# A change to a kernel

A Trainium2 kernel in Tile for eight cores. Each change is traced through the code before it is run; then its result is given, and at the end why.

## The inputs

From the reference program:

~~~python
kernel_name = 'mk_adaln_d1_jaxref_r8_d33931'
~~~

The reference program's inputs, by name, type and shape, before any split over the cores:

~~~text
L0_attn_x: bfloat16 [2, 1024, 256]
L0_attn_weight_qkv: bfloat16 [3072, 256]
L0_attn_weight_proj: bfloat16 [256, 2048]
L0_ffn_SU_ug: bfloat16 [256]
L0_ffn_SU_dp: bfloat16 [1024]
L0_ffn_Wscale_ug: bfloat16 [2048]
L0_ffn_Wscale_dp: bfloat16 [256]
L0_ffn_W_up: bfloat16 [1024, 256]
L0_ffn_W_gate: bfloat16 [1024, 256]
L0_ffn_W_down: bfloat16 [256, 1024]
L0_c: bfloat16 [2, 256]
L0_wmod: bfloat16 [256, 1536]
~~~

## The kernel

This version passes the check below. Lines that stand in the diff are not repeated here, as marked.

~~~python
# ... lines 1 to 3 stand in the diff
from concourse import mybir
BF = mybir.dt.bfloat16
F32 = mybir.dt.float32
# ... lines 7 to 19 stand in the diff
        "L0_ffn_W_gate": (all8, None),
        "L0_ffn_W_down": (all8, None),
    }
def _hadamard(n):
    h = np.ones((1, 1), np.float32)
    while h.shape[0] < n:
# ... lines 26 to 32 stand in the diff
    sel = np.zeros((128, 4, 128), np.float32)
    for r in range(8):
# ... lines 35 to 368 stand in the diff
~~~

## The check

Each version is built for the chip and then run in the instruction-level simulator with its race detector on. The run must end, and the outputs must be finite and agree with the reference within bounds. A version can fail by a data race, a semaphore race, a deadlock, NaN or inf, wrong values, a read of memory that it has not written, or a refusal by the build. The simulator fills memory that was never written with NaN and refuses most reads of bytes that still belong to an earlier tile. Tile gives a tile its slot at its first write; tiles of one tag take their slots in the order in which the code first writes them, while other ready work may be reordered; a deadlock over slots is found when the kernel is built.

## Change 1, to the kernel above

~~~diff
--- before.py
+++ after.py
@@ -1,3 +1,4 @@
+import contextlib
 import numpy as np
 import ml_dtypes
 import concourse.bass as bass
@@ -7,13 +8,13 @@
 ALU = mybir.AluOpType
 ACTF = mybir.ActivationFunctionType
 G8 = [list(range(8))]
-D = 128
 SCALE = 1.0 / float(np.sqrt(128.0))
 def input_shard_spec():
     all8 = ("core_a", "core_b", "hbm")
     grp = ("core_b", "hbm")
     return {
         "L0_attn_x": ("core_a", None, None),
+        "L0_c": ("core_a", None),
         "L0_attn_weight_qkv": (grp, None),
         "L0_attn_weight_proj": (None, grp),
         "L0_ffn_W_up": (all8, None),
@@ -26,7 +27,6 @@
         h = np.block([[h, h], [h, -h]])
     return h
 def _consts():
-    ident = np.eye(128, dtype=np.float32)
     had = _hadamard(128)
     k = np.arange(128)
     mask = np.where(k[None, :] >= k[:, None], 3.0e38, 0.0).astype(np.float32)
@@ -35,334 +35,431 @@
         for p in range(16):
             for blk in range(4):
                 sel[r * 16 + p, blk, (r // 4) * 64 + blk * 16 + p] = 1.0
-    return np.concatenate([ident, had, -had, mask, sel.reshape(128, 512)], axis=1).astype(ml_dtypes.bfloat16)
+    return np.concatenate([mask, had, -had, sel.reshape(128, 512)], axis=1).astype(ml_dtypes.bfloat16)
 def kernel(tc, ins, outs):
     nc = tc.nc
-    x = ins["L0_attn_x"]
     out = outs[0]
+    iddram = nc.inline_tensor(np.eye(128, dtype=np.float32).astype(ml_dtypes.bfloat16), name="kident")
     cdram = nc.inline_tensor(_consts(), name="kconsts")
-    import contextlib
-    es = contextlib.ExitStack()
-    with es:
+    with contextlib.ExitStack() as es:
         cp = es.enter_context(tc.tile_pool(name="const", bufs=1))
         wk = es.enter_context(tc.tile_pool(name="work", bufs=2))
         pp = es.enter_context(tc.tile_pool(name="pp", bufs=4))
-        psS = es.enter_context(tc.psum_pool(name="psS", bufs=2))
-        psO = es.enter_context(tc.psum_pool(name="psO", bufs=1))
+        psS = es.enter_context(tc.psum_pool(name="psS", bufs=3))
+        psO = es.enter_context(tc.psum_pool(name="psO", bufs=3))
         psM = es.enter_context(tc.psum_pool(name="psM", bufs=2))
-        def smallps(name="m"):
-            return psM.tile([128, 512], F32, name=name, tag="m")
+        es.enter_context(tc.manual_schedule())
+        def mps(name="m", dt=F32, w=512):
+            return psM.tile([128, w], dt, name=name, tag="m")
+        def sps(name="s", dt=F32, w=512):
+            return psS.tile([128, w], dt, name=name, tag="s")
+        def ops(name="o", dt=F32, w=258):
+            return psO.tile([128, w], dt, name=name, tag="o")
         xt = cp.tile([128, 8, 256], BF, name="xt")
-        xr = x[0].rearrange("(t p) f -> p t f", p=128)
-        for j in range(4):
-            nc.sync.dma_start(out=xt[:, 2 * j:2 * j + 2, :], in_=xr[:, 2 * j:2 * j + 2, :])
-        kc = cp.tile([128, 1024], BF, name="kc")
-        nc.scalar.dma_start(out=kc[:], in_=cdram[:, :])
-        ident = kc[:, 0:128]
+        xr = ins["L0_attn_x"][0].rearrange("(t p) f -> p t f", p=128)
+        cc2 = cp.tile([128, 2], BF, name="cc2")
+        ident = cp.tile([128, 128], BF, name="ident")
+        wm = cp.tile([128, 2, 1536], BF, name="wm")
+        wmr = ins["L0_wmod"].rearrange("(t p) f -> p t f", p=128)
+        wq = cp.tile([128, 6, 256], BF, name="wq")
+        kc = cp.tile([128, 896], BF, name="kc")
+        mask = kc[:, 0:128]
         had = kc[:, 128:256]
         nhad = kc[:, 256:384]
-        mask = kc[:, 384:512]
-        sel = kc[:, 512:1024].rearrange("p (b t) -> p b t", b=4)
-        wq = cp.tile([128, 6, 256], BF, name="wq")
-        nc.scalar.dma_start(out=wq[:], in_=ins["L0_attn_weight_qkv"].rearrange("(t p) f -> p t f", p=128))
-        wm = cp.tile([128, 2, 1536], BF, name="wm")
-        wmr = ins["L0_wmod"].rearrange("(t p) f -> p t f", p=128)
-        pid = nc.gpsimd.partition_id()
-        rows = cp.tile([24, 128], BF, name="rows")
-        cr = ins["L0_c"]
-        nc.gpsimd.dma_start(out=rows[0:4, :], in_=cr.rearrange("b (t f) -> (b t) f", f=128))
-        bsel = pid // 4
-        crr = cr.rearrange("b (t f) -> (b t) f", f=128)
-        nc.gpsimd.dma_start(out=rows[4:6, :], in_=crr[bass.ds(bsel * 2, 2), :])
-        nc.gpsimd.dma_start(out=wm[:, :, 0:512], in_=wmr[:, :, 0:512])
-        ws = ins["L0_ffn_Wscale_ug"].rearrange("(t f) -> t f", f=128)
-        nc.gpsimd.dma_start(out=rows[6:7, :], in_=ws[bass.ds(pid, 1), :])
-        nc.gpsimd.dma_start(out=rows[7:8, :], in_=ws[bass.ds(pid + 8, 1), :])
-        nc.sync.dma_start(out=rows[8:16, :], in_=ins["L0_ffn_SU_dp"].rearrange("(t f) -> t f", f=128))
-        nc.sync.dma_start(out=rows[16:18, :], in_=ins["L0_ffn_SU_ug"].rearrange("(t f) -> t f", f=128))
-        nc.sync.dma_start(out=rows[18:20, :], in_=ins["L0_ffn_Wscale_dp"].rearrange("(t f) -> t f", f=128))
-        nc.gpsimd.dma_start(out=wm[:, :, 512:1536], in_=wmr[:, :, 512:1536])
+        sel = kc[:, 384:896].rearrange("p (b t) -> p b t", b=4)
+        rows = cp.tile([14, 128], BF, name="rows")
         wug = cp.tile([128, 2, 256], BF, name="wug")
+        wdn = cp.tile([32, 1024], BF, name="wdn")
+        wp = cp.tile([128, 2, 512], BF, name="wp")
+        nc.sync.dma_start(out=xt[:, 0:2, :], in_=xr[:, 0:2, :])
+        nc.sync.dma_start(out=cc2[:], in_=ins["L0_c"][0].rearrange("(t p) -> p t", p=128))
+        nc.sync.dma_start(out=wm[:, :, 0:512], in_=wmr[:, :, 0:512])
+        nc.sync.dma_start(out=ident[:], in_=iddram[:, :])
+        nc.sync.dma_start(out=xt[:, 2:4, :], in_=xr[:, 2:4, :])
+        nc.sync.dma_start(out=wq[:], in_=ins["L0_attn_weight_qkv"].rearrange("(t p) f -> p t f", p=128))
+        nc.sync.dma_start(out=xt[:, 4:8, :], in_=xr[:, 4:8, :])
+        nc.sync.dma_start(out=kc[:], in_=cdram[:, :])
+        nc.sync.dma_start(out=wm[:, :, 512:1536], in_=wmr[:, :, 512:1536])
+        nc.sync.dma_start(out=rows[0:8, :], in_=ins["L0_ffn_SU_dp"].rearrange("(t f) -> t f", f=128))
+        nc.sync.dma_start(out=rows[8:10, :], in_=ins["L0_ffn_SU_ug"].rearrange("(t f) -> t f", f=128))
+        nc.sync.dma_start(out=rows[10:12, :], in_=ins["L0_ffn_Wscale_dp"].rearrange("(t f) -> t f", f=128))
+        pid = nc.sync.partition_id()
+        ws = ins["L0_ffn_Wscale_ug"].rearrange("(u t f) -> u t f", u=2, f=128)
+        nc.sync.dma_start(out=rows[12:14, :], in_=ws[:, bass.ds(pid, 1), :].rearrange("u t f -> (u t) f"))
+        nc.sync.dma_start(out=wp[:], in_=ins["L0_attn_weight_proj"].rearrange("(t p) f -> p t f", p=128))
         nc.sync.dma_start(out=wug[:, 0, :], in_=ins["L0_ffn_W_up"][:, :])
         nc.sync.dma_start(out=wug[:, 1, :], in_=ins["L0_ffn_W_gate"][:, :])
-        wdn = cp.tile([32, 1024], BF, name="wdn")
         nc.sync.dma_start(out=wdn[:], in_=ins["L0_ffn_W_down"][:, :])
-        wp = cp.tile([128, 2, 512], BF, name="wp")
-        nc.sync.dma_start(out=wp[:], in_=ins["L0_attn_weight_proj"].rearrange("(t p) f -> p t f", p=128))
-        nhalf = cp.tile([128, 8], F32, name="nhalf")
-        nc.gpsimd.memset(nhalf[:], -0.5)
-        ones = cp.tile([128, 128], BF, name="ones")
-        nc.vector.memset(ones[:], 1.0)
+        wrm = cp.tile([128, 512], BF, name="wrm")
+        nc.vector.memset(wrm[:], 0.0)
+        tl = cp.tile([128, 1], F32, name="tl")
+        nc.scalar.activation(tl[:], wrm[:, 0:1], ACTF.Tanh)
         vS = cp.tile([128, 8, 130], BF, name="vS")
         nc.vector.memset(vS[:, :, 128:130], 1.0)
-        ps = psM.tile([128, 512], BF, name="rt", tag="m")
-        nc.tensor.transpose(ps[:, 0:20], rows[0:20, :], kc[0:20, 0:20])
-        vec = cp.tile([128, 20], F32, name="vec")
-        nc.vector.tensor_copy(vec[:], ps[:, 0:20])
-        th = cp.tile([128, 6], F32, name="th")
-        nc.scalar.activation(th[:], vec[:, 0:6], ACTF.Tanh, scale=0.5)
-        sc1 = cp.tile([128, 6], F32, name="sc1")
-        nc.vector.scalar_tensor_tensor(sc1[:], th[:], 1.0, vec[:, 0:6], ALU.add, ALU.mult)
-        scT = cp.tile([128, 2, 3], BF, name="scT")
-        nc.vector.tensor_scalar(scT[:].rearrange("p t b -> p b t"), sc1[:].rearrange("p (b t) -> p b t", t=2), 0.5, None, ALU.mult)
-        scB = cp.tile([128, 2, 2, 64], BF, name="scB")
-        nc.gpsimd.tensor_copy(scB[:], scT[:, :, 0:2].unsqueeze(3).broadcast_to([128, 2, 2, 64]))
-        modT = cp.tile([128, 10, 3], F32, name="modT")
-        for part, blks in ((0, range(0, 4)), (1, range(4, 10))):
-            ps = smallps()
-            for n, o in enumerate(blks):
-                for t in range(2):
-                    nc.tensor.matmul(ps[:, 3 * n:3 * n + 3], lhsT=wm[:, t, o * 128:o * 128 + 128], rhs=scT[:, t, :], start=(t == 0), stop=(t == 1))
-            n = len(blks)
-            o0 = blks[0]
-            nc.vector.tensor_copy(modT[:, o0:o0 + n, :], ps[:, 0:3 * n].rearrange("p (o b) -> p o b", b=3))
-            if part == 0:
-                g1a = cp.tile([128, 2], F32, name="g1a")
-                nc.vector.tensor_scalar(g1a[:], modT[:, 2:4, 2], 1.0, None, ALU.add)
-        wqT = cp.tile([128, 2, 768], BF, name="wqT")
-        for t in range(2):
-            ps = psS.tile([128, 1024], BF, name="wt", tag="s")
-            for m in range(6):
-                nc.tensor.transpose(ps[:, m * 128:m * 128 + 128], wq[:, m, t * 128:t * 128 + 128], ident)
-            if t == 0:
-                nc.scalar.copy(wqT[:, t, :], ps[:, 0:768])
-            else:
-                nc.vector.tensor_copy(wqT[:, t, :], ps[:, 0:768])
+        def warm(n, w=512):
+            ps = mps("warm")
+            for _ in range(n):
+                nc.tensor.matmul(ps[:, 0:w], lhsT=wrm[:, 0:128], rhs=wrm[:, 0:w], start=True, stop=True)
+        warm(10)
         stats = cp.tile([128, 8, 6], F32, name="stats")
         mv = cp.tile([128, 8, 2], F32, name="mv")
         rstd = cp.tile([128, 8], F32, name="rstd")
         ve = cp.tile([128, 8], F32, name="ve")
+        nhalf = cp.tile([128, 8], F32, name="nhalf")
+        nc.gpsimd.memset(nhalf[:], -0.5)
+        nmr = cp.tile([128, 8], F32, name="nmr")
         xn = cp.tile([128, 8, 256], BF, name="xn")
         hT = cp.tile([128, 2, 1024], BF, name="hT")
         qT = cp.tile([128, 8, 4, 128], BF, name="qT")
         kT = cp.tile([128, 1024], BF, name="kT")
-        def ln_pair(j):
+        wqT = cp.tile([128, 2, 768], BF, name="wqT")
+        modT = cp.tile([128, 12], F32, name="modT")
+        g1a = cp.tile([128, 2], F32, name="g1a")
+        def ln_stats(j):
             for t in (2 * j, 2 * j + 1):
                 nc.vector.bn_stats(stats[:, t, :], xt[:, t, :])
+            for t in (2 * j, 2 * j + 1):
                 nc.vector.bn_aggr(mv[:, t, :], stats[:, t, :])
             s = slice(2 * j, 2 * j + 2)
             nc.vector.tensor_scalar(ve[:, s], mv[:, s, 1], 1e-5, None, ALU.add)
             nc.gpsimd.tensor_tensor(rstd[:, s], ve[:, s], nhalf[:, s], ALU.pow)
-            for t in (2 * j, 2 * j + 1):
-                nc.vector.tensor_scalar(xn[:, t, :], xt[:, t, :], mv[:, t, 0:1], rstd[:, t:t + 1], ALU.subtract, ALU.mult)
-            ps = psM.tile([128, 2, 256], BF, name="xT", tag="m")
-            for f in range(2):
-                for u in range(2):
-                    nc.tensor.transpose(ps[:, f, u * 128:u * 128 + 128], xn[:, 2 * j + u, f * 128:f * 128 + 128], ident)
-            for f in range(2):
-                dst = hT[:, f, j * 256:j * 256 + 256]
-                if f == 0:
-                    nc.scalar.activation(dst, ps[:, f, :], ACTF.Identity, scale=g1a[:, f:f + 1], bias=modT[:, f, 2:3])
-                else:
-                    nc.vector.tensor_scalar(dst, ps[:, f, :], g1a[:, f:f + 1], modT[:, f, 2:3], ALU.mult, ALU.add)
-        def qkv_half(hf):
+        def ln_norm(j):
+            t0, t1 = 2 * j, 2 * j + 1
+            nc.vector.scalar_tensor_tensor(nmr[:, t1:t1 + 1], mv[:, t1, 0:1], -1.0, rstd[:, t1:t1 + 1], ALU.mult, ALU.mult)
+            nc.scalar.activation(xn[:, t1, :], xt[:, t1, :], ACTF.Identity, scale=rstd[:, t1:t1 + 1], bias=nmr[:, t1:t1 + 1])
+            nc.vector.tensor_scalar(xn[:, t0, :], xt[:, t0, :], mv[:, t0, 0:1], rstd[:, t0:t0 + 1], ALU.subtract, ALU.mult)
+        def ln_transpose(j):
+            ps = mps("xT", BF)
+            for u in range(2):
+                for f in range(2):
+                    nc.tensor.transpose(ps[:, f * 256 + u * 128:f * 256 + u * 128 + 128], xn[:, 2 * j + u, f * 128:f * 128 + 128], ident[:])
+            nc.scalar.activation(hT[:, 0, j * 256:j * 256 + 256], ps[:, 0:256], ACTF.Identity, scale=g1a[:, 0:1], bias=modT[:, 0:1])
+            nc.vector.tensor_scalar(hT[:, 1, j * 256:j * 256 + 256], ps[:, 256:512], g1a[:, 1:2], modT[:, 1:2], ALU.mult, ALU.add)
+        def k_half(hf):
             tok = slice(hf * 512, hf * 512 + 512)
-            ps = psS.tile([128, 1024], F32, name="kv", tag="s")
+            ps = sps("k")
             for t in range(2):
-                nc.tensor.matmul(ps[:, 0:512], lhsT=wqT[:, t, 512:640], rhs=hT[:, t, tok], start=(t == 0), stop=(t == 1))
+                nc.tensor.matmul(ps[:], lhsT=wqT[:, t, 512:640], rhs=hT[:, t, tok], start=(t == 0), stop=(t == 1))
+            nc.vector.tensor_copy(kT[:, tok], ps[:])
+        def q_half(hf, h):
+            tok = slice(hf * 512, hf * 512 + 512)
+            ps = sps("q")
+            for t in range(2):
+                nc.tensor.matmul(ps[:], lhsT=wqT[:, t, h * 128:h * 128 + 128], rhs=hT[:, t, tok], start=(t == 0), stop=(t == 1))
+            dst = qT[:, 4 * hf:4 * hf + 4, h, :]
+            src = ps[:].rearrange("p (b q) -> p b q", b=4)
+            if h % 2 == 0:
+                nc.scalar.copy(dst, src)
+            else:
+                nc.vector.tensor_copy(dst, src)
+        def v_half(hf):
+            ps = sps("v")
             for m in range(4):
                 for t in range(2):
-                    nc.tensor.matmul(ps[:, 512 + m * 128:640 + m * 128], lhsT=hT[:, t, hf * 512 + m * 128:hf * 512 + m * 128 + 128], rhs=wqT[:, t, 640:768], start=(t == 0), stop=(t == 1))
-            nc.vector.tensor_copy(kT[:, tok], ps[:, 0:512])
-            nc.scalar.copy(vS[:, 4 * hf:4 * hf + 4, 0:128], ps[:, 512:1024].rearrange("p (m d) -> p m d", m=4))
-            for pr in range(2):
-                ps = psS.tile([128, 1024], F32, name="q", tag="s")
-                for h in range(2):
-                    for t in range(2):
-                        hh = 2 * pr + h
-                        nc.tensor.matmul(ps[:, h * 512:h * 512 + 512], lhsT=wqT[:, t, hh * 128:hh * 128 + 128], rhs=hT[:, t, tok], start=(t == 0), stop=(t == 1))
-                dst = qT[:, 4 * hf:4 * hf + 4, 2 * pr:2 * pr + 2, :].rearrange("p b h q -> p h b q")
-                src = ps[:].rearrange("p (h b q) -> p h b q", h=2, b=4)
-                if pr == 0:
-                    nc.scalar.copy(dst, src)
-                else:
-                    nc.vector.tensor_copy(dst, src)
-        for j in range(2):
-            ln_pair(j)
-        qkv_half(0)
-        for j in range(2, 4):
-            ln_pair(j)
-        qkv_half(1)
-        dg = cp.tile([128, 2, 128], BF, name="dg")
-        for u in range(2):
-            nc.vector.tensor_scalar(dg[:, u, :], ident, vec[:, 6 + u:7 + u], None, ALU.mult)
-        ps = smallps()
+                    nc.tensor.matmul(ps[:, m * 128:m * 128 + 128], lhsT=hT[:, t, hf * 512 + m * 128:hf * 512 + m * 128 + 128], rhs=wqT[:, t, 640:768], start=(t == 0), stop=(t == 1))
+            nc.scalar.copy(vS[:, 4 * hf:4 * hf + 4, 0:128], ps[:].rearrange("p (m d) -> p m d", m=4))
+        ln_stats(0)
+        ch = cp.tile([128, 2], F32, name="ch")
+        nc.vector.tensor_scalar(ch[:], cc2[:], 0.5, None, ALU.mult)
+        th = cp.tile([128, 2], F32, name="th")
+        nc.scalar.activation(th[:], cc2[:], ACTF.Tanh, scale=0.5)
+        scT = cp.tile([128, 2], BF, name="scT")
+        nc.vector.scalar_tensor_tensor(scT[:], th[:], 1.0, ch[:], ALU.add, ALU.mult)
+        ps = mps("mod1")
+        for o in range(4):
+            for t in range(2):
+                nc.tensor.matmul(ps[:, o:o + 1], lhsT=wm[:, t, o * 128:o * 128 + 128], rhs=scT[:, t:t + 1], start=(t == 0), stop=(t == 1))
+        ln_norm(0)
+        ln_stats(1)
+        nc.vector.tensor_scalar(g1a[:], ps[:, 2:4], 1.0, None, ALU.add)
+        nc.vector.tensor_copy(modT[:, 0:4], ps[:, 0:4])
+        ln_transpose(0)
+        ln_norm(1)
         for t in range(2):
-            for u in range(2):
-                nc.tensor.matmul(ps[:, t * 256 + u * 128:t * 256 + u * 128 + 128], lhsT=wug[:, u, t * 128:t * 128 + 128], rhs=dg[:, u, :], start=True, stop=True)
-        wt1 = cp.tile([128, 2, 256], BF, name="wt1")
-        nc.scalar.copy(wt1[:], ps[:].rearrange("p (t f) -> p t f", t=2))
-        pay = cp.tile([128, 768], BF, name="pay")
-        ps = smallps()
-        for a in range(2):
-            for t in range(2):
-                nc.tensor.matmul(ps[:, a * 256:a * 256 + 256], lhsT=(nhad if a == 1 and t == 1 else had), rhs=wt1[:, t, :], start=(t == 0), stop=(t == 1))
-        for a in range(2):
-            nc.vector.tensor_scalar(pay[:, a * 256:a * 256 + 256], ps[:, a * 256:a * 256 + 256], vec[:, 16 + a:17 + a], 1.0 / 16.0, ALU.mult, ALU.mult)
-        ps = psM.tile([128, 256], BF, name="wdt", tag="m")
-        for b in range(8):
-            nc.tensor.transpose(ps[:, b * 32:b * 32 + 32], wdn[:, b * 128:b * 128 + 128], kc[0:32, 0:32])
-        wd1 = cp.tile([128, 256], BF, name="wd1")
-        nc.scalar.copy(wd1[:], ps[:])
-        ps = smallps()
-        nc.tensor.matmul(ps[:, 0:256], lhsT=had, rhs=wd1[:], start=True, stop=True)
-        bt = [cp.tile([128, 8, 32], F32, name="bt%d" % s) for s in range(4)]
-        nc.scalar.mul(bt[0][:].rearrange("p b o -> p (b o)"), ps[:, 0:256], 1.0 / 64.0)
-        for s in range(3):
-            src = bt[s][:].rearrange("p (a c d) o -> p c a (d o)", c=2, d=1 << s)
-            dst = bt[s + 1][:].rearrange("p (a c d) o -> p c a (d o)", c=2, d=1 << s)
-            nc.vector.tensor_add(dst[:, 0], src[:, 0], src[:, 1])
-            nc.vector.tensor_sub(dst[:, 1], src[:, 0], src[:, 1])
-        nc.vector.tensor_tensor(pay[:, 512:768].rearrange("p (b o) -> p b o", b=8), bt[3][:], vec[:, 8:16].unsqueeze(2).broadcast_to([128, 8, 32]), ALU.mult)
-        wall = cp.tile([128, 8, 768], BF, name="wall")
-        with tc.collective(replica_groups=G8, shared_outs=[wall[:]], sems=1) as cc:
-            (recv,) = cc.sems
-            inc = cc.remote_dma_broadcast_einops(wall[:], pay[:], remote_sem=recv, repeat="R p f -> S p R f")
-            cc.wait_inc(recv, inc, acquire=[wall[:]])
+            ps = ops("wt", BF, 768)
+            for m in range(6):
+                nc.tensor.transpose(ps[:, m * 128:m * 128 + 128], wq[:, m, t * 128:t * 128 + 128], ident[:])
+            if t == 0:
+                nc.scalar.copy(wqT[:, t, :], ps[:])
+            else:
+                nc.vector.tensor_copy(wqT[:, t, :], ps[:])
+        ln_transpose(1)
+        ln_stats(2)
+        k_half(0)
+        q_half(0, 0)
+        q_half(0, 1)
+        ln_norm(2)
+        ln_stats(3)
+        q_half(0, 2)
+        q_half(0, 3)
+        ln_transpose(2)
+        ln_norm(3)
+        v_half(0)
+        vec = cp.tile([128, 14], F32, name="vec")
+        def t_vec():
+            ps = mps("vt", BF, 16)
+            nc.tensor.transpose(ps[:, 0:14], rows[:], ident[0:14, 0:14])
+            nc.vector.tensor_copy(vec[:], ps[:, 0:14])
         def clamp_gate(dst, src, tmp):
             nc.vector.tensor_scalar(tmp, src, 0.0, 2.0, ALU.is_ge, ALU.mult)
             nc.vector.tensor_scalar(tmp, tmp, -1.0, None, ALU.add)
             nc.vector.tensor_tensor(dst, src, tmp, ALU.mult)
             nc.vector.scalar_tensor_tensor(dst, dst, 0.25, tmp, ALU.max, ALU.mult)
-        ga = cp.tile([128, 2], F32, name="ga")
-        gt = cp.tile([128, 2], F32, name="gt")
-        clamp_gate(ga[:], modT[:, 4:6, 2], gt[:])
+        gate = cp.tile([128, 12], F32, name="gate")
+        gtmp = cp.tile([128, 12], F32, name="gtmp")
         dga = cp.tile([128, 2, 128], BF, name="dga")
-        for t in range(2):
-            nc.vector.tensor_scalar(dga[:, t, :], ident, ga[:, t:t + 1], None, ALU.mult)
+        pay = cp.tile([128, 784], BF, name="pay")
+        payx = pay[:, 768:776].bitcast(F32)
+        def t_mod():
+            ps = mps("mod2")
+            for o in range(4, 12):
+                for t in range(2):
+                    nc.tensor.matmul(ps[:, o:o + 1], lhsT=wm[:, t, o * 128:o * 128 + 128], rhs=scT[:, t:t + 1], start=(t == 0), stop=(t == 1))
+            nc.vector.tensor_copy(modT[:, 4:12], ps[:, 4:12])
+            clamp_gate(gate[:, 4:12], modT[:, 4:12], gtmp[:, 4:12])
+            for t in range(2):
+                nc.vector.tensor_scalar(dga[:, t, :], ident[:], gate[:, 4 + t:5 + t], None, ALU.mult)
+        def t_payx():
+            nc.vector.tensor_scalar(payx[:, 0:2], modT[:, 8:10], 1.0, None, ALU.add)
+            nc.vector.tensor_copy(payx[:, 2:4], modT[:, 6:8])
+            gw = wk.tile([128, 2], F32, name="gw")
+            nc.vector.tensor_mul(gw[:], gate[:, 10:12], vec[:, 10:12])
+            nc.vector.tensor_copy(pay[:, 776:778], gw[:])
+            nc.vector.tensor_tensor(pay[:, 778:780], gw[:], pay[:, 776:778], ALU.subtract)
         wpT = cp.tile([128, 4, 256], BF, name="wpT")
-        for pr in range(2):
-            ps = smallps()
+        def t_wp(pr):
+            ps = mps("wpt")
             for h in range(2):
                 for t in range(2):
                     nc.tensor.matmul(ps[:, h * 256 + t * 128:h * 256 + t * 128 + 128], lhsT=wp[:, t, (2 * pr + h) * 128:(2 * pr + h) * 128 + 128], rhs=dga[:, t, :], start=True, stop=True)
-            nc.scalar.copy(wpT[:, 2 * pr:2 * pr + 2, :], ps[:].rearrange("p (h f) -> p h f", h=2))
-        g1b = cp.tile([128, 2, 2], F32, name="g1b")
-        nc.vector.tensor_scalar(g1b[:], modT[:, 8:10, 0:2], 1.0, None, ALU.add)
-        dws = cp.tile([128, 2, 128], BF, name="dws")
-        for t in range(2):
-            nc.vector.tensor_scalar(dws[:, t, :], ident, vec[:, 18 + t:19 + t], None, ALU.mult)
-        ps = smallps()
-        for t in range(2):
-            nc.tensor.matmul(ps[:, 0:256], lhsT=scB[:, t].rearrange("p b q -> p (b q)"), rhs=wm[:, t, 1280:1536], start=(t == 0), stop=(t == 1))
-        for t in range(2):
-            nc.tensor.matmul(ps[:, 256 + t * 128:384 + t * 128], lhsT=ones[:], rhs=dws[:, t, :], start=True, stop=True)
-        gb0 = cp.tile([128, 512], F32, name="gb0")
-        nc.scalar.copy(gb0[:], ps[:])
+            nc.vector.tensor_copy(wpT[:, 2 * pr:2 * pr + 2, :], ps[:].rearrange("p (h f) -> p h f", h=2))
+        dg = cp.tile([128, 2, 128], BF, name="dg")
+        wt1 = cp.tile([128, 2, 256], BF, name="wt1")
+        wd1 = cp.tile([128, 256], BF, name="wd1")
+        bt = [cp.tile([128, 8, 32], F32, name="bt%d" % s) for s in range(4)]
+        wall = cp.tile([128, 8, 784], BF, name="wall")
+        def t_dg():
+            for u in range(2):
+                nc.vector.tensor_scalar(dg[:, u, :], ident[:], vec[:, 12 + u:13 + u], None, ALU.mult)
+        def t_wt1():
+            ps = mps("wt1p")
+            for t in range(2):
+                for u in range(2):
+                    nc.tensor.matmul(ps[:, t * 256 + u * 128:t * 256 + u * 128 + 128], lhsT=wug[:, u, t * 128:t * 128 + 128], rhs=dg[:, u, :], start=True, stop=True)
+            nc.vector.tensor_copy(wt1[:], ps[:].rearrange("p (t f) -> p t f", t=2))
+        def t_wdt():
+            ps = mps("wdt", BF, 256)
+            for b in range(8):
+                nc.tensor.transpose(ps[:, b * 32:b * 32 + 32], wdn[:, b * 128:b * 128 + 128], ident[0:32, 0:32])
+            nc.vector.tensor_copy(wd1[:], ps[:])
+        def t_wh():
+            ps = mps("wh")
+            for a in range(2):
+                for t in range(2):
+                    nc.tensor.matmul(ps[:, a * 256:a * 256 + 256], lhsT=(nhad if a == 1 and t == 1 else had), rhs=wt1[:, t, :], start=(t == 0), stop=(t == 1))
+            for a in range(2):
+                nc.vector.tensor_scalar(pay[:, a * 256:a * 256 + 256], ps[:, a * 256:a * 256 + 256], vec[:, 8 + a:9 + a], 1.0 / 16.0, ALU.mult, ALU.mult)
+        def t_wdh():
+            ps = mps("wdh", F32, 256)
+            nc.tensor.matmul(ps[:], lhsT=had, rhs=wd1[:], start=True, stop=True)
+            nc.vector.tensor_scalar(bt[0][:].rearrange("p b o -> p (b o)"), ps[:], 1.0 / 64.0, None, ALU.mult)
+            for s in range(3):
+                src = bt[s][:].rearrange("p (a c d) o -> p c a (d o)", c=2, d=1 << s)
+                dst = bt[s + 1][:].rearrange("p (a c d) o -> p c a (d o)", c=2, d=1 << s)
+                nc.gpsimd.tensor_tensor(dst[:, 0], src[:, 0], src[:, 1], ALU.add)
+                nc.gpsimd.tensor_tensor(dst[:, 1], src[:, 0], src[:, 1], ALU.subtract)
+            nc.gpsimd.tensor_tensor(pay[:, 512:768].rearrange("p (b o) -> p b o", b=8), bt[3][:], vec[:, 0:8].unsqueeze(2).broadcast_to([128, 8, 32]), ALU.mult)
+        def exch(dst, src, **pat):
+            with tc.collective(replica_groups=G8, shared_outs=[dst], sems=1) as cc:
+                (recv,) = cc.sems
+                inc = cc.remote_dma_broadcast_einops(dst, src, remote_sem=recv, **pat)
+                cc.wait_inc(recv, inc, acquire=[dst])
+        def t_wgather():
+            exch(wall[:], pay[:], repeat="R p f -> S p R f")
         GB = cp.tile([128, 256], F32, name="GB")
-        gbt = cp.tile([128, 256], F32, name="gbt")
-        clamp_gate(GB[:], gb0[:, 0:256], gbt[:])
-        nc.vector.tensor_mul(GB[:], GB[:], gb0[:, 256:512])
-        lsum = cp.tile([128, 8, 4], F32, name="lsum")
-        def attn_block(i, part, slot):
-            o = psO.tile([128, 2, 512], F32, name="o", tag="o")
-            n = i + 1
-            pairs = [(k, min(k + 2, n)) for k in range(0, n, 2)]
-            for k0, k1 in pairs:
-                s = psS.tile([128, 1024], F32, name="s", tag="s")
-                for k in range(k0, k1):
-                    nc.tensor.matmul(s[:, (k - k0) * 512:(k - k0) * 512 + 512], lhsT=kT[:, k * 128:k * 128 + 128], rhs=qT[:, i].rearrange("p h q -> p (h q)"), start=True, stop=True)
-                w = (k1 - k0) * 512
-                p = pp.tile([128, 1024], BF, name="p", tag="p")
-                nc.scalar.activation(p[:, 0:w], s[:, 0:w], ACTF.Exp, scale=SCALE)
-                if k1 == n:
-                    dsl = p[:, w - 512:w].rearrange("p (h q) -> p h q", h=4)
-                    nc.vector.tensor_tensor(dsl, dsl, mask.unsqueeze(1).broadcast_to([128, 4, 128]), ALU.min)
-                for k in range(k0, k1):
-                    for h in range(4):
-                        nc.tensor.matmul(o[:, h // 2, (h % 2) * 129:(h % 2) * 129 + 129], lhsT=p[:, (k - k0) * 512 + h * 128:(k - k0) * 512 + h * 128 + 128], rhs=vS[:, k, 0:129], start=(k == 0 and h % 2 == 0), stop=(k == n - 1 and h % 2 == 1), skip_group_check=True)
-            ov = o[:, :, 0:258].rearrange("p j (h d) -> p j h d", h=2)
-            nc.vector.tensor_copy(lsum[:, i].rearrange("p (j h) -> p j h", j=2), ov[:, :, :, 128])
-            rl = wk.tile([128, 4], F32, name="rl", tag="rl")
-            nc.vector.reciprocal(rl[:], lsum[:, i])
-            on = wk.tile([128, 4, 128], BF, name="on", tag="on")
-            for j in range(2):
-                nc.vector.tensor_tensor(on[:, 2 * j:2 * j + 2, :], ov[:, j, :, 0:128], rl[:, 2 * j:2 * j + 2].unsqueeze(2).broadcast_to([128, 2, 128]), ALU.mult)
-            pt = psM.tile([128, 4, 128], BF, name="oT", tag="m")
+        gcol = cp.tile([128, 2, 4, 64], BF, name="gcol")
+        def t_gcol():
+            for b in range(2):
+                nc.gpsimd.tensor_copy(gcol[:, b], wall[:, 4 * b, 776:780].unsqueeze(2).broadcast_to([128, 4, 64]))
+        def t_GB():
+            ps = mps("gb", F32, 256)
+            for b in range(2):
+                for t in range(2):
+                    for hl in range(2):
+                        nc.tensor.matmul(ps[64 * b:64 * b + 64, t * 128:t * 128 + 128], lhsT=gcol[:, b, 2 * hl + t, :], rhs=ident[:], start=(hl == 0), stop=(hl == 1))
+            nc.scalar.copy(GB[:], ps[:])
+        rl = cp.tile([128, 8, 4], F32, name="rl")
+        part = [cp.tile([128, 4, 256], BF, name="part%d" % c) for c in range(2)]
+        rec = [cp.tile([128, 1024], BF, name="rec%d" % c) for c in range(2)]
+        order = [3, 0, 1, 2, 4, 5, 6, 7]
+        units = []
+        for i in order:
+            ks = [i] + list(range(i))
+            for n, k in enumerate(ks):
+                units.append((i, k, n == 0, n == len(ks) - 1))
+        P = {}
+        O = {}
+        def emit_qk(u):
+            i, k, first, last = units[u]
+            s = sps()
+            nc.tensor.matmul(s[:], lhsT=kT[:, k * 128:k * 128 + 128], rhs=qT[:, i].rearrange("p h q -> p (h q)"), start=True, stop=True)
+            p = pp.tile([128, 4, 128], BF, name="p", tag="p")
+            nc.scalar.activation(p[:].rearrange("p h q -> p (h q)"), s[:], ACTF.Exp, scale=SCALE)
+            if k == i:
+                nc.vector.tensor_tensor(p[:], p[:], mask.unsqueeze(1).broadcast_to([128, 4, 128]), ALU.min)
+            P[u] = p
+        def emit_pv(u):
+            i, k, first, last = units[u]
+            if first:
+                O[i] = [ops(), ops()]
+            p = P.pop(u)
             for h in range(4):
-                nc.tensor.transpose(pt[:, h, :], on[:, h, :], ident)
+                o = O[i][h // 2]
+                nc.tensor.matmul(o[:, (h % 2) * 129:(h % 2) * 129 + 129], lhsT=p[:, h, :], rhs=vS[:, k, 0:129], start=(first and h % 2 == 0), stop=(last and h % 2 == 1), skip_group_check=True)
+            if last:
+                on = wk.tile([128, 4, 128], BF, name="on", tag="on")
+                for j in range(2):
+                    ov = O[i][j][:].rearrange("p (h d) -> p h d", h=2)
+                    nc.vector.reciprocal(rl[:, i, 2 * j:2 * j + 2], ov[:, :, 128])
+                    nc.vector.tensor_tensor(on[:, 2 * j:2 * j + 2, :], ov[:, :, 0:128], rl[:, i, 2 * j:2 * j + 2].unsqueeze(2).broadcast_to([128, 2, 128]), ALU.mult)
+                return on
+        def emit_tr(i, on):
+            pt = mps("oT", BF)
+            for h in range(4):
+                nc.tensor.transpose(pt[:, h * 128:h * 128 + 128], on[:, h, :], ident[:])
             ot = wk.tile([128, 4, 128], BF, name="ot", tag="ot")
-            nc.vector.tensor_copy(ot[:], pt[:])
-            pj = smallps("pj")
+            nc.scalar.copy(ot[:].rearrange("p h q -> p (h q)"), pt[:])
+            return ot
+        def emit_proj(i, ot):
+            pj = mps("pj", F32, 256)
             for h in range(4):
-                nc.tensor.matmul(pj[:, 0:256], lhsT=ot[:, h, :], rhs=wpT[:, h, :], start=(h == 0), stop=(h == 3))
-            nc.vector.scalar_tensor_tensor(part[:, slot, :], xt[:, i, :], 0.25, pj[:, 0:256], ALU.mult, ALU.add)
-        def exchange(part, recvt):
-            with tc.collective(replica_groups=G8, shared_outs=[recvt[:]], sems=1) as cc:
-                (recv,) = cc.sems
-                inc = cc.remote_dma_broadcast_einops(recvt[:], part[:].rearrange("p b f -> p (b f)"), remote_sem=recv, rearrange="R (S p) f -> S (R p) f")
-                cc.wait_inc(recv, inc, acquire=[recvt[:]])
-        def ffn(recvt, c):
-            px = smallps("x1")
-            rv = recvt[:].rearrange("p (b f) -> p b f", b=4)
-            for b in range(4):
-                nc.tensor.matmul(px[:, 0:256], lhsT=sel[:, b, :], rhs=rv[:, b, :], start=(b == 0), stop=(b == 3))
-            x1 = wk.tile([128, 256], F32, name="x1", tag="x1")
-            nc.scalar.copy(x1[:], px[:, 0:256])
-            st = wk.tile([128, 6], F32, name="st", tag="st")
-            m2 = wk.tile([128, 2], F32, name="m2", tag="m2")
-            nc.vector.bn_stats(st[:], px[:, 0:256])
-            nc.vector.bn_aggr(m2[:], st[:])
-            v2 = wk.tile([128, 2], F32, name="v2", tag="v2")
-            nc.vector.tensor_scalar(v2[:, 0:1], m2[:, 1:2], 1e-5, None, ALU.add)
-            nc.gpsimd.tensor_tensor(v2[:, 1:2], v2[:, 0:1], nhalf[:, 0:1], ALU.pow)
-            xn2 = wk.tile([128, 256], BF, name="xn2", tag="xn2")
-            nc.vector.tensor_scalar(xn2[:], px[:, 0:256], m2[:, 0:1], v2[:, 1:2], ALU.subtract, ALU.mult)
-            pt = psM.tile([128, 2, 128], BF, name="x2T", tag="m")
-            for t in range(2):
-                nc.tensor.transpose(pt[:, t, :], xn2[:, t * 128:t * 128 + 128], ident)
-            h2 = wk.tile([128, 2, 128], BF, name="h2", tag="h2")
-            for t in range(2):
-                for b in range(2):
-                    nc.vector.tensor_scalar(h2[:, t, b * 64:b * 64 + 64], pt[:, t, b * 64:b * 64 + 64], g1b[:, t, b:b + 1], modT[:, 6 + t, b:b + 1], ALU.mult, ALU.add)
-            gT = wk.tile([128, 8, 128], BF, name="gT", tag="gT")
-            for hf in range(2):
-                pg = smallps("pg")
-                pu = smallps("pu")
-                for r in range(4):
-                    R = hf * 4 + r
-                    for t in range(2):
-                        nc.tensor.matmul(pg[:, r * 128:r * 128 + 128], lhsT=wall[:, R, t * 256 + 128:t * 256 + 256], rhs=h2[:, t, :], start=(t == 0), stop=(t == 1))
-                for r in range(4):
-                    R = hf * 4 + r
-                    for t in range(2):
-                        nc.tensor.matmul(pu[:, r * 128:r * 128 + 128], lhsT=wall[:, R, t * 256:t * 256 + 128], rhs=h2[:, t, :], start=(t == 0), stop=(t == 1))
+                nc.tensor.matmul(pj[:], lhsT=ot[:, h, :], rhs=wpT[:, h, :], start=(h == 0), stop=(h == 3))
+            nc.vector.scalar_tensor_tensor(part[i // 4][:, i % 4, :], xt[:, i, :], 0.25, pj[:], ALU.mult, ALU.add)
+        class Ffn:
+            def __init__(self, c):
+                self.c = c
+            def sel(self):
+                px = mps("x1", F32, 256)
+                rv = rec[self.c][:].rearrange("p (b f) -> p b f", b=4)
+                for b in range(4):
+                    nc.tensor.matmul(px[:], lhsT=sel[:, b, :], rhs=rv[:, b, :], start=(b == 0), stop=(b == 3))
+                st = wk.tile([128, 6], F32, name="st", tag="st")
+                m2 = wk.tile([128, 4], F32, name="m2", tag="m2")
+                nc.vector.bn_stats(st[:], px[:])
+                nc.vector.bn_aggr(m2[:, 0:2], st[:])
+                nc.vector.tensor_scalar(m2[:, 3:4], m2[:, 1:2], 1e-5, None, ALU.add)
+                nc.gpsimd.tensor_tensor(m2[:, 2:3], m2[:, 3:4], nhalf[:, 0:1], ALU.pow)
+                self.x1 = wk.tile([128, 256], F32, name="x1", tag="x1")
+                nc.scalar.copy(self.x1[:], px[:])
+                self.xn2 = wk.tile([128, 256], BF, name="xn2", tag="xn2")
+                nc.vector.tensor_scalar(self.xn2[:], self.x1[:], m2[:, 0:1], m2[:, 2:3], ALU.subtract, ALU.mult)
+            def tr(self):
+                pt = mps("x2T", BF, 256)
+                for t in range(2):
+                    nc.tensor.transpose(pt[:, t * 128:t * 128 + 128], self.xn2[:, t * 128:t * 128 + 128], ident[:])
+                self.h2 = wk.tile([128, 2, 128], BF, name="h2", tag="h2")
+                for t in range(2):
+                    for b in range(2):
+                        wx = wall[:, 4 * b, 768:776].bitcast(F32)
+                        src = pt[:, t * 128 + b * 64:t * 128 + b * 64 + 64]
+                        dst = self.h2[:, t, b * 64:b * 64 + 64]
+                        if t == 0:
+                            nc.scalar.activation(dst, src, ACTF.Identity, scale=wx[:, t:t + 1], bias=wx[:, 2 + t:3 + t])
+                        else:
+                            nc.vector.tensor_scalar(dst, src, wx[:, t:t + 1], wx[:, 2 + t:3 + t], ALU.mult, ALU.add)
+                self.gT = wk.tile([128, 8, 128], BF, name="gT", tag="gT")
+            def ug(self, hf):
+                pg = sps("pg")
+                pu = sps("pu")
+                for dst, off in ((pg, 128), (pu, 0)):
+                    for r in range(4):
+                        R = hf * 4 + r
+                        for t in range(2):
+                            nc.tensor.matmul(dst[:, r * 128:r * 128 + 128], lhsT=wall[:, R, t * 256 + off:t * 256 + off + 128], rhs=self.h2[:, t, :], start=(t == 0), stop=(t == 1))
                 tg = wk.tile([128, 512], F32, name="tg", tag="tg")
                 nc.scalar.activation(tg[:], pg[:], ACTF.Tanh, scale=0.5)
                 sg = wk.tile([128, 512], F32, name="sg", tag="sg")
                 nc.vector.scalar_tensor_tensor(sg[:], tg[:], 1.0, pg[:], ALU.add, ALU.mult)
-                nc.vector.tensor_tensor(gT[:, hf * 4:hf * 4 + 4, :].rearrange("p r q -> p (r q)"), sg[:], pu[:], ALU.mult)
-            py = smallps("py")
-            for k in range(8):
-                nc.tensor.matmul(py[:, 0:256].rearrange("p (r o) -> p r o", r=8), lhsT=gT[:, k, :], rhs=wall[:, :, 512 + k * 32:544 + k * 32], start=(k == 0), stop=(k == 7))
-            y1 = wk.tile([128, 256], F32, name="y1", tag="y1")
-            nc.vector.tensor_tensor(y1[:], py[:, 0:256], GB[:], ALU.mult)
-            yo = wk.tile([128, 256], BF, name="yo", tag="yo")
-            nc.vector.tensor_tensor(yo[:], y1[:], x1[:], ALU.add)
-            return yo
-        def gather_out(yo, c):
-            ev = cp.tile([128, 8, 256], BF, name="ev%d" % c)
-            with tc.collective(replica_groups=G8, shared_outs=[ev[:]], sems=1) as cc:
-                (recv,) = cc.sems
-                inc = cc.remote_dma_broadcast_einops(ev[:], yo[:], remote_sem=recv, repeat="R p f -> S p R f")
-                cc.wait_inc(recv, inc, acquire=[ev[:]])
-            for b in range(2):
-                for blk in range(4):
-                    t0 = (4 * (1 - c) + blk) * 128
-                    dst = out[b, t0:t0 + 128, :].rearrange("(r p) f -> p r f", r=8)
-                    eng = nc.sync if blk % 2 == 0 else nc.scalar
-                    eng.dma_start(out=dst, in_=ev[b * 64 + blk * 16:b * 64 + blk * 16 + 16])
-        partA = cp.tile([128, 4, 256], BF, name="partA")
-        partB = cp.tile([128, 4, 256], BF, name="partB")
-        recA = cp.tile([128, 1024], BF, name="recA")
-        recB = cp.tile([128, 1024], BF, name="recB")
-        for i in range(4, 8):
-            attn_block(i, partA, i - 4)
-        exchange(partA, recA)
-        for i in range(0, 4):
-            attn_block(i, partB, i)
-        exchange(partB, recB)
-        yA = ffn(recA, 0)
-        gather_out(yA, 0)
-        yB = ffn(recB, 1)
-        gather_out(yB, 1)
+                nc.vector.tensor_tensor(self.gT[:, hf * 4:hf * 4 + 4, :].rearrange("p r q -> p (r q)"), sg[:], pu[:], ALU.mult)
+            def down(self):
+                py = mps("py", F32, 256)
+                for k in range(8):
+                    nc.tensor.matmul(py[:].rearrange("p (r o) -> p r o", r=8), lhsT=self.gT[:, k, :], rhs=wall[:, :, 512 + k * 32:544 + k * 32], start=(k == 0), stop=(k == 7))
+                y1 = wk.tile([128, 256], F32, name="y1", tag="y1")
+                nc.vector.tensor_tensor(y1[:], py[:], GB[:], ALU.mult)
+                self.yo = wk.tile([128, 256], BF, name="yo", tag="yo")
+                nc.vector.tensor_tensor(self.yo[:], y1[:], self.x1[:], ALU.add)
+            def gather(self):
+                c = self.c
+                ev = cp.tile([128, 8, 256], BF, name="ev%d" % c)
+                exch(ev[:], self.yo[:], repeat="R p f -> S p R f")
+                for b in range(2):
+                    dst = out[b, c * 512:c * 512 + 512, :].rearrange("(q r) f -> q r f", r=8)
+                    eng = nc.sync if b == 0 else nc.scalar
+                    eng.dma_start(out=dst, in_=ev[b * 64:b * 64 + 64])
+        fa, fb = Ffn(0), Ffn(1)
+        nu = len(units)
+        todo = {u: [] for u in range(nu + 12)}
+        def at(u, f):
+            todo[u].append(f)
+        at(0, lambda: ln_transpose(3))
+        at(0, t_vec)
+        at(1, lambda: k_half(1))
+        at(1, t_mod)
+        at(2, lambda: q_half(1, 0))
+        at(3, lambda: q_half(1, 1))
+        at(3, lambda: t_wp(0))
+        at(4, lambda: t_wp(1))
+        at(4, lambda: q_half(1, 2))
+        at(5, lambda: q_half(1, 3))
+        at(6, lambda: v_half(1))
+        at(7, t_dg)
+        at(9, t_wt1)
+        at(10, t_wdt)
+        at(12, t_wh)
+        at(13, t_wdh)
+        at(13, t_payx)
+        UA = 9 + 5
+        at(UA + 2, t_wgather)
+        at(26, fa.sel)
+        at(29, t_gcol)
+        at(31, t_GB)
+        at(33, fa.tr)
+        emit_qk(0)
+        emit_qk(1)
+        for u in range(nu):
+            if u + 2 < nu:
+                emit_qk(u + 2)
+            on = emit_pv(u)
+            if on is not None:
+                i = units[u][0]
+                cell = {}
+                def f_tr(i=i, on=on, cell=cell):
+                    cell["ot"] = emit_tr(i, on)
+                def f_pj(i=i, cell=cell):
+                    emit_proj(i, cell["ot"])
+                if u < nu - 1:
+                    at(u + 3, f_tr)
+                    at(u + 5, f_pj)
+                    if u == 9:
+                        at(u + 5, lambda: exch(rec[0][:], part[0][:].rearrange("p b f -> p (b f)"), rearrange="R (p S) f -> S (R p) f"))
+                else:
+                    last = (f_tr, f_pj)
+            for f in todo[u]:
+                f()
+        for u in range(nu, nu + 12):
+            for f in todo[u]:
+                f()
+        fa.ug(0)
+        last[0]()
+        fa.ug(1)
+        last[1]()
+        exch(rec[1][:], part[1][:].rearrange("p b f -> p (b f)"), rearrange="R (p S) f -> S (R p) f")
+        fa.down()
+        fb.sel()
+        fa.gather()
+        fb.tr()
+        fb.ug(0)
+        fb.ug(1)
+        fb.down()
+        fb.gather()
~~~

### Trace

1. Hunks in order.
- Imports: `contextlib` at the top; `D` dropped.
- Sharding: `"L0_c": ("core_a", None)`, so each core gets its own batch row.
- Constants: `ident` moves to `kident`; `kc` shrinks to 896 columns.
- Pools: psS 3, psO 3, psM 2 buffers, plus `tc.manual_schedule()`.
- Loads: all on `nc.sync`; `rows` is [14,128]; `pid` is read on sync.
- LN/QKV: split into `ln_*`, `k_half`, `q_half`, `v_half`.
- Weight work: `pay` and `wall` widen from 768 to 784 columns; `payx` is a bitcast.
- Gate: `gcol` and `GB` come from gathered columns.
- Attention: one unit per (i,k), order `[3, 0, 1, 2, 4, 5, 6, 7]`, tags s, o, m, p, on, ot.
- Exchange and FFN: `R (p S) f` split, `Ffn` class, `todo` table, gathers.

2. Batch selection. Old code took row `pid // 4`; the new one reads `ins["L0_c"][0]`. x is already sharded on `core_a` and read as `x[0]`. `wall[:, 4 * b, ...]` takes core 4b for batch b, consistent with cores 0-3 and 4-7. This closes.

3. Constants and rows. `kc` is mask 0:128, had 128:256, nhad 256:384, sel 384:896, matching the concatenation order and 128*3+512 = 896. Rows: 0:8 SU_dp, 8:10 SU_ug, 10:12 Wscale_dp, 12:14 Wscale_ug. All 14 rows are loaded before `rows[:]` is transposed. Readers use `vec[:, 0:8]`, `8 + a`, `10:12` and `12 + u`, which agree.

4. PSUM. 3+3+2 = 8 banks. The largest tiles are s at 2048 bytes, o at max(258*4 = 1032, 768*2 = 1536), and m at 2048. Each fits one bank. Does the second head lose its sum in an o bank? Per tile only `h % 2 == 0` starts, on the first unit. The Trainium skill's PSUM page says `first_mm` clears bits over the bank and quadrants, so the later head overwrites and then adds. `t_GB` writes 64 partitions per batch, each group finished before the next starts; clearing bits leaves finished data. Closed.

5. Units. Lengths are 4,1,2,3,5,6,7,8, total 36. Last units: i=3 at 3, i=0 at 4, i=1 at 6, i=2 at 9, i=4 at 14, i=5 at 20, i=6 at 27, i=7 at 35. `emit_qk(u + 2)` runs before `emit_pv(u)`, so at most p(u), p(u+1), p(u+2) live: three of 4 slots. The half-1 data: qk(10) is emitted at u=8, while `k_half(1)` is at 1, q halves at 2 to 5 and `v_half(1)` at 6. Written in time.

6. Slots of `on`, two buffers. on(3) is written at u=3, on(0) at u=4, on(1) at u=6. on(3) is read by `f_tr` at 3+3 = 6, and `todo[6]` runs after `emit_pv(6)`. So the third `on` is written in code before the first is read. Is that a cycle? The VectorE write waits for PE's transpose of on(3). PE before that transpose has pv(6) and `v_half(1)`, which need p(6), hT, and an s slot freed by ScalarE. The oT slot was freed by the copy of `t_wp(0)` at u=3. None needs the blocked VectorE write. With order held per engine there is no cycle; a builder that allocated strictly in global code order would stall. The printed lines do not settle how `manual_schedule` does this, so it stays a minor risk. on(2) at u=9 takes the slot whose transpose is at 7; on(4) at 14 takes one read at 9.

7. Other wk tags. ot(3) is written at 6 and read at 8; ot(0) 7 and 9; ot(1) at 9 takes ot(3)'s slot, already read. x1, h2, gT and yo have two users each, fa and fb. pg and pu use two of three s slots. Closed.

8. Exchange 0. `at(u + 5, ...)` for u=9 gives 14, after f_pj of i=2, appended first. Projections: i=3 at 8, i=0 at 9, i=1 at 11, i=2 at 14. All four slots of `part[0]` are written. Exchange 1 follows `last[1]()`, after i=4 at 19, i=5 at 25, i=6 at 32. Every core emits the same collective order. Closed.

9. Index map. Core S receives source partition p*8+S into r*16+p, and `sel` sends this to (r//4)*64+blk*16+p. The output row is (q r) with q = blk*16+p and r = S: token blk*128+p*8+S. It matches.

10. `Ffn.sel` uses `sel[:, b, :]`: class names are not seen from method bodies, so the name is the constant slice. `wx` begins at byte 4b*1568+1536, a multiple of 4, legal under the Trainium skill's operand alignment rule for fp32.

11. Who writes `pay`, [128, 784]? `t_wh` at 12 writes 0:512. `t_wdh` at 13 writes 512:768. `t_payx` writes `payx[:, 0:2]` and `payx[:, 2:4]`, i.e. bf16 columns 768:776. Then `pay[:, 776:778]` and `pay[:, 778:780]`. Sum: 780 columns.

12. Are columns 780:784 written elsewhere? No memset of `pay` exists, and it is a `cp` tile with one buffer. The reader is `exch(wall[:], pay[:], repeat="R p f -> S p R f")` at u=16, which takes all 784 columns. So the broadcast on each core reads 4 columns, 8 bytes per partition, that nothing has written. Before the change, `pay` had 768 columns, all written.

13. Do those columns have a consumer? `ug` reads below 512, `down` reads 512:768, `wx` 768:776, `gcol` 776:780. The NaN copies in `wall[..., 780:784]` reach no arithmetic, so the output stays finite. The fault is the read itself, on every schedule, at the wgather. Whether the simulator polices a remote DMA source as it does an engine read is not printed.

14. Engine operands. `gcol` and the butterflies on GpSimd are SBUF only. `on` and `sg` each take one PSUM input on VectorE. Closed.

15. Ranking. The certain defect is the broadcast reading `pay[:, 780:784]`, met at unit 16 on all cores and schedules, and the check names reading unwritten memory as a failure. Behind it stands the `on` slot order of step 6, only possible. If padding reads by a DMA are tolerated, nothing else found stands in the way of a pass. The forecast is a read of never-written memory, with real doubt.

Verdict before the run: it reads memory that it has not written, or goes out of bounds (chance of passing: 42 in 100).

### Result

The version read memory that it had not written, or went out of bounds.

~~~text
concourse.bass_interp.WorkerFailure: Worker process crashed during simulation: 2 (exit code 1), 3 (exit code 1), 5 (exit code 1), 6 (exit code 1), 8 (exit code 1)
Worker 2 raised RuntimeError: Attempt to read data for sbuf tensor pay_298 (id: 39) accessed memory that's partially uninitialized
(The other workers' errors are in this exception's `raised`, and on stderr.)
~~~

## Trying a fix

Steps 11 and 12 of the trace found this fault: `pay_298` is the 784-column tile `pay`, and its partially uninitialized bytes are columns 780:784, which `exch(wall[:], pay[:], ...)` sends. The repair writes this padding once beside the allocation, keeping the 784-column layout.

~~~diff
--- before.py
+++ after.py
@@ -210,4 +210,5 @@
         dga = cp.tile([128, 2, 128], BF, name="dga")
         pay = cp.tile([128, 784], BF, name="pay")
+        nc.vector.memset(pay[:, 780:784], 0.0)
         payx = pay[:, 768:776].bitcast(F32)
         def t_mod():
~~~

With the memset, 512 + 256 + 8 + 4 + 4 = 784 columns of `pay` are written before `t_wgather` at unit 16. The new write overlaps no other and adds no slot or space. The build already passed, so a slot deadlock is unlikely. What remains is a fault after the gather, in the exchanges, the `Ffn` stages or the values, which the crash could have hidden; the trace found none there. Chance of passing: 82 in 100.

The patched version produced NaN or inf.

~~~text
concourse.bass_interp.WorkerFailure: Worker process crashed during simulation: 1 (exit code 1), 3 (exit code 1), 4 (exit code 1)
Worker 1 raised bass_rust.NonfiniteError: pay_298 has 3 nan elements, 0.0029894770408163264%
(The other workers' errors are in this exception's `raised`, and on stderr.)
~~~

### A second try, on top of the first

The first cause was right: the uninitialized read is gone, and a fault it hid now shows. The sent tile `pay_298` holds 3 NaN among 128 * 784 = 100352 bf16 elements, which is the 0.00299 percent printed. The change's line `payx = pay[:, 768:776].bitcast(F32)` stores four fp32 numbers as eight bf16 columns. The low half of a finite fp32 is arbitrary bits, and 1 bf16 pattern in 256 is NaN; 128 * 4 = 512 low halves make about 2 likely. A real NaN in `vec` would spoil whole groups of 32 columns or more. Step 11 counted those columns but not their dtype. The repair sends rounded part and remainder, as `gw` does in 776:780, in the same eight columns, and adds them after the gather; `wx`, the bitcast of `wall`, goes too.

~~~diff
--- before.py
+++ after.py
@@ -211,5 +211,5 @@
         pay = cp.tile([128, 784], BF, name="pay")
         nc.vector.memset(pay[:, 780:784], 0.0)
-        payx = pay[:, 768:776].bitcast(F32)
+        mx = cp.tile([128, 4], F32, name="mx")
         def t_mod():
             ps = mps("mod2")
@@ -222,6 +222,8 @@
                 nc.vector.tensor_scalar(dga[:, t, :], ident[:], gate[:, 4 + t:5 + t], None, ALU.mult)
         def t_payx():
-            nc.vector.tensor_scalar(payx[:, 0:2], modT[:, 8:10], 1.0, None, ALU.add)
-            nc.vector.tensor_copy(payx[:, 2:4], modT[:, 6:8])
+            nc.vector.tensor_scalar(mx[:, 0:2], modT[:, 8:10], 1.0, None, ALU.add)
+            nc.vector.tensor_copy(mx[:, 2:4], modT[:, 6:8])
+            nc.vector.tensor_copy(pay[:, 768:772], mx[:])
+            nc.vector.tensor_tensor(pay[:, 772:776], mx[:], pay[:, 768:772], ALU.subtract)
             gw = wk.tile([128, 2], F32, name="gw")
             nc.vector.tensor_mul(gw[:], gate[:, 10:12], vec[:, 10:12])
@@ -280,6 +282,8 @@
         GB = cp.tile([128, 256], F32, name="GB")
         gcol = cp.tile([128, 2, 4, 64], BF, name="gcol")
+        wxf = cp.tile([128, 2, 4], F32, name="wxf")
         def t_gcol():
             for b in range(2):
+                nc.vector.tensor_tensor(wxf[:, b, :], wall[:, 4 * b, 768:772], wall[:, 4 * b, 772:776], ALU.add)
                 nc.gpsimd.tensor_copy(gcol[:, b], wall[:, 4 * b, 776:780].unsqueeze(2).broadcast_to([128, 4, 64]))
         def t_GB():
@@ -362,5 +366,5 @@
                 for t in range(2):
                     for b in range(2):
-                        wx = wall[:, 4 * b, 768:776].bitcast(F32)
+                        wx = wxf[:, b, :]
                         src = pt[:, t * 128 + b * 64:t * 128 + b * 64 + 64]
                         dst = self.h2[:, t, b * 64:b * 64 + 64]
~~~

Every column of `pay` now holds a finite bf16 number. `wxf` is written at unit 29, after the gather of unit 16 and before `fa.tr` at 33. The two parts keep about 16 significant bits of each scale and shift, ample beside the bf16 result. The new tiles hold 48 bytes of data per partition. VectorE now waits for the gather at unit 29, which closes no cycle. Faults in later stages, never yet reached, are the remaining risk. Chance of passing: 84 in 100.

The patched version passed the check.

The pass confirms the two patches together; the patched version was not run on a chip. Both patches only quiet the check, since by the code a chip never uses the padding and reads the fp32 bytes back whole: the memset alone ended the uninitialized read, and the finite pair ended the NaN report. It gives up exact fp32 scale and shift values, and VectorE waits for the gather at unit 29. "A real NaN in `vec` would spoil whole groups of 32 columns or more" is false for `vec[:, 10:12]`: each spoils two columns of `pay`.

## Why change 1 failed

The first rule comes from the check: reading unwritten memory can fail a version, even when nothing uses the value. Before the change the 768-column `pay` was written in full.

The second rule is borne out by the runs: a tile broadcast with `repeat=` in its own dtype, as `pay[:]` is here, is tested for NaN in that dtype, whatever view wrote it. A finite fp32 number stored through a `bitcast` can therefore fail as two bf16 elements. Before the change `pay` held only bf16 results, and `modT` stayed on its own core as fp32.

For a chip, the code shows no use of columns 780:784, so stale padding would be broadcast and never used. The fp32 bits in 768:776 would be copied as bytes and read back through the same `bitcast` in `wx`, so their low halves would never be used as bf16 numbers (not run).

On a chip. Only the checker objects to this; by the code and the pages no harm to the result on a chip follows (not run).

The trace in hindsight. Steps 11 and 12 decided the first failure. Step 13 left open whether a remote DMA source is policed; the error on `pay` settles that the source of this `repeat=` broadcast is, since no other read of `pay` takes an unwritten column.

The second fault was in sight too. Step 10 checked the alignment of `wx`, and step 11 placed `payx` in bf16 columns, but neither asked whether fp32 halves are finite as bf16. Step 15 then saw nothing else in the way of a pass.

Step 6 rested partly on a guess about how `manual_schedule` hands out the two `on` slots. The simulation started, so the build found no slot deadlock, and the patched version passes with that `on` order untouched.

To carry over. When a tile sent whole in a broadcast is widened, add up the columns its writers cover and compare the sum with the tile's width, padding included, even where no consumer reads the padding. Then check that every column holds a finite number in the tile's own dtype, above all where a `bitcast` view wrote it.
